# A change to a kernel

A Trainium2 kernel in raw Bass. Each change is traced through the code before it is run; then its result is given, and at the end why.

## The inputs

From the reference program:

~~~python
kernel_name = 'mk_gnn_preln_d4_gnn_r16_48b6d7'
~~~

The reference program's inputs, by name, type and shape:

~~~text
x: float32 [6250, 128]
src: int32 [106250]
dst: int32 [106250]
edge_weight: float32 [106250]
L0_gnn_reaction_features: float32 [3125, 128]
L0_gnn_W: float32 [2, 128, 128]
L0_gnn_att: float32 [2, 256]
L0_gnn_bias: float32 [2, 128]
L0_gnn_gamma: float32 [2, 128]
L0_gnn_beta: float32 [2, 128]
L1_gnn_mW1: float32 [256, 128]
L1_gnn_mb1: float32 [128]
L1_gnn_mW2: float32 [128, 128]
L1_gnn_mb2: float32 [128]
L1_gnn_uW1: float32 [256, 128]
L1_gnn_ub1: float32 [128]
L1_gnn_uW2: float32 [128, 128]
L1_gnn_ub2: float32 [128]
L2_gnn_W_src: float32 [128, 128]
L2_gnn_b_src: float32 [128]
L2_gnn_W_dst: float32 [128, 128]
L2_gnn_b_dst: float32 [128]
L2_gnn_W1a: float32 [128, 128]
L2_gnn_W1b: float32 [128, 128]
L2_gnn_b1: float32 [128]
L2_gnn_W2: float32 [128, 128]
L2_gnn_b2: float32 [128]
L2_gnn_W3: float32 [128, 128]
L2_gnn_b3: float32 [128]
L2_gnn_ln_g: float32 [128]
L2_gnn_ln_b: float32 [128]
L2_gnn_Wg1a: float32 [128, 128]
L2_gnn_Wg1b: float32 [128, 128]
L2_gnn_bg1: float32 [128]
L2_gnn_Wg2: float32 [128, 1]
L2_gnn_bg2: float32 [1]
L2_gnn_W_out: float32 [128, 128]
L2_gnn_b_out: float32 [128]
L3_gnn_W1: float32 [128, 128]
L3_gnn_a_src1: float32 [4, 32]
L3_gnn_a_dst1: float32 [4, 32]
L3_gnn_b1: float32 [128]
L3_gnn_W2: float32 [128, 128]
L3_gnn_a_src2: float32 [4, 32]
L3_gnn_a_dst2: float32 [4, 32]
L3_gnn_b2: float32 [128]
~~~

## The kernel

This version passes the check below. Parts that the changes do not touch are left out, as marked.

~~~python
from collections import namedtuple
from contextlib import ExitStack
import numpy as np
import concourse.bass as bass
from concourse import mybir
F32 = mybir.dt.float32
I32 = mybir.dt.int32
BF16 = mybir.dt.bfloat16
ALU = mybir.AluOpType
ACT = mybir.ActivationFunctionType
AX = mybir.AxisListType
N = 6250
# ... lines 13 to 26 left out
NT = 4 * NG
# ... lines 28 to 32 left out
TW = 132
# ... lines 34 to 49 left out
ORDER = "abafcdee"
TURNS = {"a": NG, "b": NG, "f": NG, "c": NG, "d": NG, "e": NO}
KEPT = {"a": 0, "b": 48, "f": 16, "c": 16, "d": 0, "e": 32}
RING = {"a": 8, "b": 4, "f": 4, "c": 4, "d": 4, "e": 4}
# ... lines 54 to 58 left out
def raised_before(p):
    at = Signals(*(CREDIT + SORTED.get(n, 0) + sum(TURNS[k] * RAISED[k].get(n, 0) for k in ORDER[:p]) for n in NAMES))
    ring = [sum((128 if k == "e" else 64) * len(range(s, TURNS[k], RING[k])) for k in ORDER[:p] if s < RING[k])
            for s in range(8)]
    return at, ring
def kept_before(p):
    return sum(KEPT[k] * (TURNS[k] // 4) for k in ORDER[:p])
# ... lines 66 to 75 left out
def build(nc, a, out):
    ctx = ExitStack()
    dram = lambda n, s, d=F32: nc.dram_tensor(n, s, d, kind="Internal").ap()
    sb = lambda n, s, d=F32: ctx.enter_context(nc.sbuf_tensor(n, s, d))
    sem = lambda n: ctx.enter_context(nc.semaphore(n))
    with ctx:
        recd = [dram(f"pieces{o}", (PIECES + 128, 2 * SLOTS)) for o in range(2)]
        tab = {w: dram(f"tab{w}", (NB * 128, w)) for w in (TW, TW3, 128, 256)}
# ... lines 84 to 109 left out
        s_met = sem("met")
        met = {}
# ... lines 112 to 129 left out
        def rows_of(table, b0, n, w):
            return table[b0 * 128:(b0 + n) * 128, 0:w].rearrange("(b p) c -> p b c", p=128)
# ... lines 132 to 142 left out
        s_ring = [sem(f"ring{r}") for r in range(8)]
# ... lines 144 to 406 left out
            own(ve, "ve", ve.tensor_scalar(cbi[0:NB, o:o + 1], PS[0:NB, 0, 480 + o:481 + o], 255.0, None, ALU.add))
            own(ve, "ve", ve.tensor_scalar(cbi[0:NB, o:o + 1], cbi[0:NB, o:o + 1], 8, None, ALU.arith_shift_right))
            ve.tensor_copy(cbq[0:NB, o:o + 1], cbi[0:NB, o:o + 1]).then_inc(s_cq, 1)
            ve.wait_ge(s_bq, o + 1)
            own(ve, "ve", ve.tensor_copy(bsq[0:NB, o:o + 1], PS[0:NB, 0, 490 + o:491 + o]))
            ve.tensor_scalar(from_, io464[0:NB, :], bsq[0:NB, o:o + 1], None, ALU.is_ge).then_inc(s_bc, 1)
            ve.wait_ge(s_bl, o + 1)
            ve.tensor_scalar(BLK[0:1, o, :], PS[0:1, 4 + o, 0:NT // 2], -1.0, None, ALU.add).then_inc(s_blr, 1)
        def ordered_pe(pe, o):
            if o == 1:
                pe.wait_ge(s_blr, 2)
            pe.wait_ge(s_rec[o], 16)
            for w in range(2):
                for c in range(8):
                    piece = LD[o].rearrange("p (c s w) -> p c s w", c=8, w=2)[:, c, :, w]
                    mm = pe.matmul(PS[:, 4 * o + 2 * w + c // 4, 116 * (c % 4):116 * (c % 4) + 116], piece, ident[0:116, 0:116],
                                   start=True, stop=True)
            mm.then_inc(s_back, 1)
        def ordered_ve(ve, o):
            ve.wait_ge(s_back, o + 1)
            half = lambda v: v.rearrange("p (h t) -> p h t", h=2)
            named, weight = (PS[:, 4 * o + 2 * w:4 * o + 2 * w + 2, 0:NT // 2] for w in (o, 1 - o))
            own(ve, "ve", ve.tensor_scalar(half(gi), named, -1.0, None, ALU.add))
            ve.tensor_copy(half(WGT[:, o, :]), weight)
            ve.tensor_scalar(gl, gi, 127, None, ALU.bitwise_and).then_inc(s_sorted, 1)
            ve.wait_ge(s_sorted, o + 1)
            ve.tensor_tensor(LOW[:, o, :], gl, gi, ALU.min)
            own(ve, "ve", ve.tensor_scalar(go, gi, 7, None, ALU.arith_shift_right))
            own(ve, "ve", ve.scalar_tensor_tensor(gi, go, 0.0, spread, ALU.is_lt, ALU.mult))
            own(ve, "ve", ve.tensor_tensor(IDX[:, o, :], go, gi, ALU.add))
            if o == 1:
                own(ve, "ve", ve.tensor_scalar(IDX[:, 2, :], IDX[:, 1, :], RF - 1, None, ALU.min))
        def load_x_sp(sp):
            sp.wait_ge(s_x0, 1)
            for b in range(0, NB - 1, 4):
                sp.dma_start(X[:, b:b + 4, :], rows_of(a["x"], b, 4, 128)).then_inc(s_x, 16)
            sp.dma_start(X[0:N - (NB - 1) * 128, NB - 1, :], a["x"][(NB - 1) * 128:N, :]).then_inc(s_x, 16)
        BNN = WK[:, 8000:8294].rearrange("p (b s) -> p b s", s=6)
        MVN = WK[:, 8300:8398].rearrange("p (b s) -> p b s", s=2)
        RSN, PWN, NMN = WK[:, 8400:8449], WK[:, 8450:8499], WK[:, 8500:8549]
        S1, S2, S3 = WK[:, 8550:8599], WK[:, 8600:8649], WK[:, 8650:8699]
        s_var, s_rstd, s_scale, s_normed = sem("var"), sem("rstd"), sem("scale"), sem("normed")
        norms = {"ve": 0, "po": 0, "ac": 0}
        def stats_ve(ve, T, n):
            for b in range(NB):
                last = ve.bn_stats(BNN[:, b, :], T[:, b, 0:128])
            own(ve, "ve", last)
            for b in range(NB):
                last = ve.bn_aggr(MVN[:, b, :], BNN[:, b, :])
            own(ve, "ve", last)
            ve.memset(PWN, -0.5)
            ve.tensor_scalar(RSN, MVN[:, :, 1], EPS, None, ALU.add).then_inc(s_var, 1)
            ve.wait_ge(s_rstd, n)
        def stats_po(po, n):
            po.wait_ge(s_var, n)
            po.tensor_tensor(RSN, RSN, PWN, ALU.pow).then_inc(s_rstd, 1)
        def norm_ve(ve, n, k):
            stats_ve(ve, X, n)
            ve.scalar_tensor_tensor(NMN, MVN[:, :, 0], -1.0, RSN, ALU.mult, ALU.mult).then_inc(s_scale, 1)
        def norm_ac(ac, k):
            ac.wait_ge(s_scale, k)
            for b in range(NB):
                last = ac.activation(H[:, b, :], X[:, b, :], ACT.Relu, bias=NMN[:, b:b + 1], scale=RSN[:, b:b + 1])
            last.then_inc(s_normed, 1)
        def blocks(eng, o, g, n=2):
            _, v = nc.values_load_multi_w_load_instructions(
                BLK[0:1, o, bass.ds(g * n, n)], engines=[eng.engine], min_val=0, max_val=NB - 1,
                skip_runtime_bounds_check_because="node numbers are below 6250, so blocks are below 49")
            return v
        def four(g):
            return slice(g * 4, g * 4 + 4) if isinstance(g, int) else bass.ds(g * 4, 4)
        def low(o, g):
# ... lines 479 to 492 stand in the diff
        TB = [B2[:, 3300 + 768 * i:4068 + 768 * i] for i in range(4)]
        TBt, TBo = [t[:, 0:256].bitcast(BF16) for t in TB], [t[:, 256:768] for t in TB]
        TBu = [t[:, 256:768].bitcast(BF16).rearrange("p (n two) -> p n two", two=2)[:, :, 1] for t in TB]
        TBb = [B2[0:15, 6400 + 256 * i:6656 + 256 * i].bitcast(BF16) for i in range(4)]
        s_kh, s_kp, s_kt = sem("k_onehot"), sem("k_turned"), sem("k_read")
        s_kb, s_kn = sem("k_bits"), sem("k_bits_read")
        s_kd = [sem(f"k_kept{i}") for i in range(4)]
        s_k0 = [sem(f"k_kept0{i}") for i in range(4)]
        kat = lambda o: CREDIT + NG * (1 - o)
        def kept(eng, o, g, r):
            if g >= 4:
                if o:
                    eng.wait_ge(s_kd[r % 4], kept_before(1) + 48 * (g // 4))
                else:
                    eng.wait_ge(s_k0[r % 4], 32 * (g // 4))
        def streamed(eng, p, g, r):
            base, n = kept_before(p), KEPT[ORDER[p]]
            eng.wait_ge(s_kd[r % 4], base + n * (g // 4 + 1) if isinstance(g, int) else (g - r % 4) * (n // 4) + (base + n))
        def stream_sp(sp, p, o, ST):
            at, ring = raised_before(p)
            for g in range(NG):
                sp.wait_ge(S.ag, at.ag + g - 3)
                sp.dma_start(ST[:, g % 4, :], oht[o][g]).then_inc(s_kd[g % 4], 16)
        def split_ve(ve, part, whole, tmp):
            own(ve, "ve", ve.tensor_copy(part(0), whole))
            own(ve, "ve", ve.tensor_tensor(tmp, whole, part(0), ALU.subtract))
            own(ve, "ve", ve.tensor_copy(part(1), tmp))
            own(ve, "ve", ve.tensor_tensor(part(2), tmp, part(1), ALU.subtract))
        def bits_ve(ve):
            own(ve, "ve", ve.tensor_copy(pidi, pidx))
            for k in range(7):
                last = ve.tensor_scalar(bti[:, k:k + 1], pidi, k, 1, ALU.arith_shift_right, ALU.bitwise_and)
            own(ve, "ve", last)
            ve.tensor_copy(BITS[:, 0:7], bti)
            ve.tensor_copy(BITS[:, 7:14], bti)
            ve.memset(BITS[:, 14:15], 1.0)
            own(ve, "ve", ve.tensor_scalar(bbi, pidx, 7.0, None, ALU.is_ge))
            own(ve, "ve", ve.tensor_scalar(bsc, bbi, -2.0, 1.0, ALU.mult, ALU.add))
        def bits_pe(pe, o, g, r, OT, bank, n):
            pe.wait_ge(s_kt, kat(o) + g + 1)
            pe.wait_ge(s_kn, kat(o) + g + 1 - n)
            pe.matmul(PS[0:15, bank + r % n, :], BITS[:, 0:15], OT[r % 4], start=True, stop=True).then_inc(s_kb, 1)
        def bits_ac(ac, o, g, r, TO, bank, n):
            ac.wait_ge(s_kb, kat(o) + g + 1)
            ac.activation(TO[r % 4], PS[0:15, bank + r % n, :], ACT.Identity, bias=bbi[0:15, :],
                          scale=bsc[0:15, :]).then_inc(s_kn, 1)
        def k_ve(ve, g, r):
            kept(ve, 0, g, r)
            ve.tensor_tensor(TBo[r % 4].rearrange("p (k n) -> p k n", n=128), io4, low(0, g),
                             ALU.is_equal).then_inc(s_kh, 1)
        def k_pe(pe, g, r):
            pe.wait_ge(s_kh, CREDIT + g + 1)
            pe.wait_ge(s_kt, kat(0) + g - 1)
            for k in range(4):
                t = pe.transpose(PS[:, r % 2, 64 * k:64 * k + 64].bitcast(BF16), TBu[r % 4][:, 128 * k:128 * k + 128], identb)
            t.then_inc(s_kp, 1)
        def k_ac(ac, g, r):
            kept(ac, 0, g, r)
            ac.wait_ge(s_kp, CREDIT + g + 1)
            ac.activation(TBt[r % 4], PS[:, r % 2, 0:256].bitcast(BF16), ACT.Copy).then_inc(s_kt, 1)
        def k1_sp(sp):
            for g in range(NG):
                sp.wait_ge(s_kn, kat(1) + g + 1)
                sp.dma_start(oht[1][g, :, 0:256].bitcast(BF16), bTBt[g % 4]).then_inc(s_kd[g % 4], 16)
                sp.dma_start(oht[1][g, :, 256:768], bOH[:, g % 8, :, :].rearrange("p k n -> p (k n)")).then_inc(s_kd[g % 4], 16)
                sp.dma_start(bitd[1][g], bTBb[g % 4]).then_inc(s_kd[g % 4], 16)
            for i in range(4):
                sp.wait_ge(s_kd[i], kept_before(2))
        def f_sp(sp, p):
            at, ring = raised_before(p)
            for g in range(NG):
                sp.wait_ge(S.ag, at.ag + g - 3)
                sp.dma_start(fST[:, g % 4, :], oht[1][g]).then_inc(s_kd[g % 4], 16)
            for i in range(4):
                sp.wait_ge(s_k0[i], 32 * (NG // 4))
        fa = [[WK[:, 0:7900], 0], [B2[:, 200:NB * 260], 0]]
        aG, aOH, aVA, aXR, aOT = room(fa, 8, 4, TW), room(fa, 8, 4, 128), room(fa, NT), room(fa, 4, 4, 128), room(fa, 4, 512)
        aN1, aR = room(fa, 512), room(fa, 2, 4, 133)
        aTM, aE, aLR, aOLD, aT2 = room(fa, 2), room(fa, 4), room(fa, 4), room(fa, 2, 2), room(fa, 2, 2)
        aY, aDD, aEX, aEW, aNB = room(fa, 4, 2, 3), room(fa, 8, 6), room(fa, 8, 6), room(fa, 2, 4), room(fa, 1)
        aSF = B2[:, 0:NB * 2]
        as2 = PS[:, 5, 0:8].rearrange("p (k c) -> p k c", c=2)
        aAG = lambda r, k: PS[:, 6 + r % 2, 256 * k:256 * k + 130]
        def a_po(po, p):
            meet(po)
# ... lines 578 to 585 stand in the diff
                m, e, x, f, w = turn(j, u, 3), turn(j, u, 5), turn(j, u, 8), turn(j, u, 0), turn(j, u, 6)
                if m:
                    gm, rm = m
                    qm, ym = rm % 2, rm % 4
                    vm = blocks(ve, 0, gm)
                    ve.wait_ge(S.m5, at.m5 + gm)
                    ve.wait_ge(S.xt, at.xt + gm + 1)
                    ve.tensor_reduce(aTM, PS[:, qm:qm + 1, :].rearrange("p b (q n) -> p (b q) n", n=256),
                                     AX.X, ALU.max).then_inc(S.tm, 1)
                if x:
                    gx, rx = x
                    vx = blocks(ve, 0, gx)
                    ve.wait_ge(S.ag, at.ag + gx + 1)
                    ve.wait_ge(S.xb, at.xb + gx)
                    d = accf[:, bass.ds(vx[0] * 133, 129)]
                    i = ve.scalar_tensor_tensor(d, d, aEX[:, rx, 4:5], aAG(rx, 0)[:, 0:129], ALU.mult, ALU.add)
                    if l == 0:
                        b = nvf[:, bass.ds(vx[0] * 12 + 6, 1)]
                        i = ve.tensor_tensor(b, b, aAG(rx, 0)[:, 129:130], ALU.add)
                    i.then_inc(S.xa, 1)
                if m:
                    ve.wait_ge(S.tm, at.tm + gm + 1)
                    mx = aSF[:, bass.ds(vm[0] * 2 + 1, 1)]
                    ve.tensor_copy(aOLD[:, 0, 0:1], mx)
                    ve.tensor_copy(aY[:, ym, 0, 1:2], aSF[:, bass.ds(vm[0] * 2, 1)])
                    ve.tensor_tensor(mx, mx, aTM[:, 0:1], ALU.max).then_inc(S.m1, 1)
                if x:
                    ve.wait_ge(S.xa, at.xa + gx + 1)
                    d = accf[:, bass.ds(vx[1] * 133, 129)]
                    i = ve.scalar_tensor_tensor(d, d, aEX[:, rx, 5:6], aAG(rx, 1)[:, 0:129], ALU.mult, ALU.add)
                    if l == 0:
                        b = nvf[:, bass.ds(vx[1] * 12 + 6, 1)]
                        i = ve.tensor_tensor(b, b, aAG(rx, 1)[:, 129:130], ALU.add)
                    i.then_inc(S.xb, 1)
                if f:
                    gf, rf = f
                    ve.tensor_tensor(aOH[:, rf, :, :], io4, low(0, gf), ALU.is_equal).then_inc(S.oh, 1)
                if w:
                    gw, rw = w
                    qw = rw % 2
                    we = WGT[:, 0, four(gw)]
                    ve.wait_ge(S.ex, at.ex + gw + 1)
                    ve.tensor_tensor(aEW[:, qw, :], aEX[:, rw, 0:4], we, ALU.mult).then_inc(S.p3, 1)
                    ve.tensor_copy(aR[:, qw, :, 128], aEX[:, rw, 0:4])
                    ve.scalar_tensor_tensor(aR[:, qw, :, 129], we, -1.0, we, ALU.mult, ALU.max)
                if m:
                    ve.wait_ge(S.m1, at.m1 + gm + 1)
                    mx = aSF[:, bass.ds(vm[1] * 2 + 1, 1)]
                    ve.tensor_copy(aOLD[:, 1, 0:1], mx)
                    ve.tensor_copy(aY[:, ym, 1, 1:2], aSF[:, bass.ds(vm[1] * 2, 1)])
                    ve.tensor_tensor(mx, mx, aTM[:, 1:2], ALU.max).then_inc(S.m2, 1)
                if w:
                    ve.wait_ge(S.p3, at.p3 + gw + 1)
                    ve.tensor_tensor(aR[:, qw, :, 0:128], aG[:, rw, :, 0:128],
                                     aEW[:, qw, :].unsqueeze(2).broadcast_to([128, 4, 128]), ALU.mult).then_inc(S.r, 1)
                if e:
                    ge, re_ = e
                    ve.wait_ge(S.s2, at.s2 + ge + 1)
                    ve.wait_ge(S.p2, at.p2 + ge)
                    ve.tensor_tensor(aE, aG[:, re_, :, 128], as2[:, :, 0], ALU.add).then_inc(S.e1, 1)
                if m:
                    ve.wait_ge(S.m2, at.m2 + gm + 1)
                    ve.tensor_tensor(aOLD[:, :, 1], aOLD[:, :, 0], aTM, ALU.max).then_inc(S.m3, 1)
                if e:
                    ve.wait_ge(S.e1, at.e1 + ge + 1)
                    ve.scalar_tensor_tensor(aLR, aE, 0.2, aE, ALU.mult, ALU.max).then_inc(S.e2, 1)
                if m:
                    ve.wait_ge(S.m3, at.m3 + gm + 1)
                    ve.tensor_tensor(aT2, aOLD, aY[:, ym, :, 1:2].broadcast_to([128, 2, 2]), ALU.add).then_inc(S.m4, 1)
                if e:
                    ve.wait_ge(S.e2, at.e2 + ge + 1)
                    ve.tensor_tensor(aE, aLR, as2[:, :, 1], ALU.subtract).then_inc(S.e3, 1)
# ... lines 658 to 673 left out
        def a_ac(ac, p):
            at, ring = raised_before(p)
            def body(j, u):
                if f := turn(j, u, 1):
# ... lines 678 to 682 left out
                    ac.wait_ge(s_ring[r], landed(g, r, 8, ring[r]))
                    ac.wait_ge(S.xt, at.xt + g - 3)
                    ac.wait_ge(S.n1, at.n1 + g + 1)
                    for k in range(4):
                        i = ac.activation(aXR[:, r % 4, k, :], aN1[:, 128 * k:128 * k + 128], ACT.Identity,
                                          bias=aG[:, r, k, 128:129])
# ... lines 689 to 739 left out
        bG, bOH, bOT, bR = room(fb, 4, 4, TW), room(fb, 8, 4, 128), room(fb, 2, 512), room(fb, 2, 4, 133)
# ... lines 741 to 774 left out
        def b_po(po, p):
            at, ring = raised_before(p)
            for g in range(NG):
                po.wait_ge(S.r, at.r + g - 3)
                rows_po(po, p, 2, tab[TW], bG, g)
        def b_ve(ve, p):
            at, ring = raised_before(p)
            def body(j, u):
                if f := turn(j, u, 6):
                    add_ve(ve, at, 1, *f, AGb)
                if f := turn(j, u, 4):
                    g, r = f
                    q = r % 2
                    w2 = WGT[:, 1, four(g)]
                    ve.wait_ge(S.ex, at.ex + g + 1)
                    ve.wait_ge(S.ag, at.ag + g - 1)
                    ve.scalar_tensor_tensor(bR[:, q, :, 128], w2, -1.0, w2, ALU.mult, ALU.max)
                    ve.tensor_tensor(bEW[:, q, :], bEX[:, r % 4, :], w2, ALU.mult).then_inc(S.p3, 1)
                    ve.wait_ge(S.p3, at.p3 + g + 1)
                    ve.tensor_tensor(bR[:, q, :, 0:128], bG[:, r % 4, :, 0:128],
                                     bEW[:, q, :].unsqueeze(2).broadcast_to([128, 4, 128]), ALU.mult).then_inc(S.r, 1)
                if f := turn(j, u, 3):
                    g, r = f
                    q = r % 2
                    ve.wait_ge(s_ring[r % 4], landed(g, r, 4, ring[r % 4]))
                    ve.wait_ge(S.sv, at.sv + g + 1)
                    ve.wait_ge(S.ex, at.ex + g - 1)
                    ve.tensor_tensor(bE[:, q, :], bG[:, r % 4, :, 128], PS[:, 2 + q, 0:4], ALU.add).then_inc(S.e1, 1)
                    ve.tensor_scalar(bVA[:, q, :], LOW[:, 1, four(g)], 0.0, None, ALU.is_ge).then_inc(S.va, 1)
                    ve.wait_ge(S.e1, at.e1 + g + 1)
                    ve.scalar_tensor_tensor(bLR[:, q, :], bE[:, q, :], 0.2, bE[:, q, :], ALU.mult,
                                            ALU.max).then_inc(S.e2, 1)
                    ve.wait_ge(S.e2, at.e2 + g + 1)
                    ve.tensor_tensor(bE[:, q, :], bLR[:, q, :], bG[:, r % 4, :, 129], ALU.subtract).then_inc(S.e3, 1)
                    ve.wait_ge(S.va, at.va + g + 1)
                    ve.wait_ge(S.e3, at.e3 + g + 1)
                    ve.tensor_tensor(bDD[:, q, :], bE[:, q, :], bVA[:, q, :], ALU.mult).then_inc(S.p2, 1)
                if f := turn(j, u, 0):
                    kept(ve, 1, *f)
                    onehot_ve(ve, at, 1, *f, bOH)
            sweep(6, body)
        def b_ac(ac, p):
            at, ring = raised_before(p)
            def body(j, u):
                if f := turn(j, u, 3):
                    g, r = f
                    ac.wait_ge(S.p2, at.p2 + g + 1)
                    ac.wait_ge(S.r, at.r + g - 3)
                    ac.activation(bEX[:, r % 4, :], bDD[:, r % 2, :], ACT.Exp).then_inc(S.ex, 1)
                if f := turn(j, u, 1):
                    g, r = f
                    kept(ac, 1, g, r)
                    ac.wait_ge(S.pt, at.pt + g + 1)
                    ac.activation(bTBt[r % 4], PS[:, r % 2, :], ACT.Copy).then_inc(s_kt, 1)
                    turned_ac(ac, at, g, r, bOT, r % 2)
                if f := turn(j, u, 2):
                    bits_ac(ac, 1, *f, bTBb, 6, 2)
            sweep(3, body)
        def b_pe(pe, p):
            at, ring = raised_before(p)
            def body(j, u):
                if f := turn(j, u, 2):
                    bits_pe(pe, 1, *f, bTBt, 6, 2)
                if f := turn(j, u, 5):
                    sum_pe(pe, at, *f, bOH, bR, AGb, 2)
                if f := turn(j, u, 2):
                    g, r = f
                    v = blocks(pe, 1, g)
                    pe.wait_ge(S.ot, at.ot + g + 1)
                    pe.wait_ge(S.p2, at.p2 + g - 1)
                    for k in range(4):
                        mm = pe.matmul(PS[:, 2 + r % 2, k:k + 1], bOT[:, r % 2, 128 * k:128 * k + 128],
                                       B2[:, bass.ds(v[k // 2], 1)], start=True, stop=True)
                    mm.then_inc(S.sv, 1)
                if f := turn(j, u, 1):
                    turn_pe(pe, at, *f, bOH, f[1] % 2, 2)
            sweep(5, body)
        fST = B2[:, 200:200 + 4 * 768].rearrange("p (r c) -> p r c", r=4)
        fSTt = fST.rearrange("p r c -> p (r c)").bitcast(BF16).rearrange("p (r c) -> p r c", r=4)[:, :, 0:512]
        fSTo = fST[:, :, 256:768].rearrange("p r (k n) -> p r k n", k=4)
        BP = B2[:, 0:76].bitcast(BF16)
        def f_po(po, p):
# ... lines 857 to 864 stand in the diff
                if f := turn(j, u, 0):
                    k_ve(ve, *f)
                if f := turn(j, u, 5):
                    add_ve(ve, at, 1, *f, AGb)
                if f := turn(j, u, 3):
                    g, r = f
                    q = r % 2
                    w2 = WGT[:, 1, four(g)]
                    ve.wait_ge(S.ex, at.ex + g + 1)
                    ve.wait_ge(S.ag, at.ag + g - 1)
                    ve.scalar_tensor_tensor(bR[:, q, :, 128], w2, -1.0, w2, ALU.mult, ALU.max)
                    ve.tensor_tensor(bEW[:, q, :], bEX[:, r % 4, :], w2, ALU.mult).then_inc(S.p3, 1)
                    ve.wait_ge(S.p3, at.p3 + g + 1)
                    ve.tensor_tensor(bR[:, q, :, 0:128], bG[:, r % 4, :, 0:128],
                                     bEW[:, q, :].unsqueeze(2).broadcast_to([128, 4, 128]), ALU.mult).then_inc(S.r, 1)
                if f := turn(j, u, 2):
                    g, r = f
                    q = r % 2
                    ve.wait_ge(s_ring[r % 4], landed(g, r, 4, ring[r % 4]))
                    ve.wait_ge(S.sv, at.sv + g + 1)
                    ve.wait_ge(S.ex, at.ex + g - 1)
                    ve.tensor_tensor(bE[:, q, :], bG[:, r % 4, :, 128], PS[:, 2 + q, 0:4], ALU.add).then_inc(S.e1, 1)
                    ve.tensor_scalar(bVA[:, q, :], LOW[:, 1, four(g)], 0.0, None, ALU.is_ge).then_inc(S.va, 1)
                    ve.wait_ge(S.e1, at.e1 + g + 1)
                    ve.scalar_tensor_tensor(bLR[:, q, :], bE[:, q, :], 0.2, bE[:, q, :], ALU.mult,
                                            ALU.max).then_inc(S.e2, 1)
                    ve.wait_ge(S.e2, at.e2 + g + 1)
                    ve.tensor_tensor(bE[:, q, :], bLR[:, q, :], bG[:, r % 4, :, 129], ALU.subtract).then_inc(S.e3, 1)
                    ve.wait_ge(S.va, at.va + g + 1)
                    ve.wait_ge(S.e3, at.e3 + g + 1)
                    ve.tensor_tensor(bDD[:, q, :], bE[:, q, :], bVA[:, q, :], ALU.mult).then_inc(S.p2, 1)
            sweep(5, body)
        def f_ac(ac, p):
            at, ring = raised_before(p)
            def body(j, u):
                if f := turn(j, u, 2):
                    g, r = f
                    ac.wait_ge(S.p2, at.p2 + g + 1)
                    ac.wait_ge(S.r, at.r + g - 3)
                    ac.activation(bEX[:, r % 4, :], bDD[:, r % 2, :], ACT.Exp).then_inc(S.ex, 1)
                if f := turn(j, u, 1):
                    k_ac(ac, *f)
                if f := turn(j, u, 2):
                    g, r = f
                    bits_ac(ac, 0, g, r, TBb, 6, 2)
                    ac.wait_ge(s_kn, kat(0) + g + 1)
                    ac.dma_start(oht[0][g], TB[r % 4]).then_inc(s_k0[r % 4], 16)
                    ac.dma_start(bitd[0][g], TBb[r % 4]).then_inc(s_k0[r % 4], 16)
            sweep(2, body)
        def f_pe(pe, p):
            at, ring = raised_before(p)
            def body(j, u):
                if f := turn(j, u, 2):
                    bits_pe(pe, 0, *f, TBt, 6, 2)
                if f := turn(j, u, 1):
                    k_pe(pe, *f)
                if f := turn(j, u, 4):
                    sum_pe(pe, at, f[0], f[1] % 4, fSTo, bR, AGb, 2)
                if f := turn(j, u, 1):
                    g, r = f
                    v = blocks(pe, 1, g)
                    streamed(pe, p, g, r)
                    pe.wait_ge(S.p2, at.p2 + g - 1)
                    for k in range(4):
                        for i in range(3):
                            mm = pe.matmul(PS[:, 2 + r % 2, k:k + 1], fSTt[:, r % 4, 128 * k:128 * k + 128],
                                           BP[:, bass.ds(v[k // 2] * 3 + i, 1)], start=i == 0, stop=i == 2)
                    mm.then_inc(S.sv, 1)
            sweep(4, body)
        fc = [[WK[:, 0:8704], 0]]
        cG, cR, cZ = room(fc, 4, 4, 128), room(fc, 2, 4, 133), room(fc, 2, 512)
        cST = room(fc, 4, 768)
        cSTt = cST.rearrange("p r c -> p (r c)").bitcast(BF16).rearrange("p (r c) -> p r c", r=4)[:, :, 0:512]
        cSTo = cST[:, :, 256:768].rearrange("p r (k n) -> p r k n", k=4)
        SQP = B2[:, 0:NB * 192].bitcast(BF16)
        def c_po(po, p):
            meet(po)
# ... lines 942 to 949 stand in the diff
                if f := turn(j, u, 4):
                    add_ve(ve, at, 0, *f, AGb)
                if f := turn(j, u, 2):
                    g, r = f
                    ve.wait_ge(s_ring[r % 4], landed(g, r, 4, ring[r % 4]))
                    ve.wait_ge(S.sv, at.sv + g + 1)
                    ve.wait_ge(S.r, at.r + g - 1)
                    ve.tensor_tensor(cZ[:, r % 2, :], PS[:, 2 + r % 2, :],
                                     cG[:, r % 4, :, :].rearrange("p k d -> p (k d)"), ALU.add).then_inc(S.z, 1)
            own(ve, "ve", ve.memset(cR[:, :, :, 128], 1.0))
            meet(ve)
            sweep(4, body)
        def c_ac(ac, p):
            at, ring = raised_before(p)
            def body(j, u):
                if f := turn(j, u, 2):
                    g, r = f
                    ac.wait_ge(S.z, at.z + g + 1)
                    ac.wait_ge(S.ag, at.ag + g - 1)
                    ac.activation(cR[:, r % 2, :, 0:128], cZ[:, r % 2, :].rearrange("p (k d) -> p k d", d=128),
                                  ACT.Relu).then_inc(S.r, 1)
            meet(ac)
            sweep(2, body)
        def c_pe(pe, p):
            at, ring = raised_before(p)
            def body(j, u):
                if f := turn(j, u, 3):
                    sum_pe(pe, at, f[0], f[1] % 4, cSTo, cR, AGb, 2)
                if f := turn(j, u, 1):
                    g, r = f
                    v = blocks(pe, 0, g)
                    streamed(pe, p, g, r)
                    pe.wait_ge(S.z, at.z + g - 1)
                    for k in range(4):
                        for i in range(3):
                            mm = pe.matmul(PS[:, 2 + r % 2, 128 * k:128 * k + 128], cSTt[:, r % 4, 128 * k:128 * k + 128],
                                           SQP[:, bass.ds(v[k // 2] * 384 + 128 * i, 128)], start=i == 0, stop=i == 2)
                    mm.then_inc(S.sv, 1)
            meet(pe)
            sweep(3, body)
        fd = [[WK[:, 0:8704], 0]]
        dOH, dOT, dR, dH2, dZ3 = room(fd, 8, 4, 128), room(fd, 2, 512), room(fd, 2, 4, 133), room(fd, 512), room(fd, 2, 512)
        dBN, dMV = room(fd, 2, 4, 6), room(fd, 2, 4, 2)
        dVE, dRS, dTH, dGW, dGT, dNM, dGL = (room(fd, 2, 4) for _ in range(7))
        dPW = room(fd, 4)
        hf, xf = flat(H[:, :, :]), flat(X[:, :, :])
        dG = hf[:, 0:4096].rearrange("p (r k d) -> p r k d", r=4, k=4)
        dZ = hf[:, 4096:6144].rearrange("p (a b) -> p a b", a=2)
        dHG = xf[:, 0:1024].rearrange("p (a b) -> p a b", a=2)
        dGG = xf[:, 1024:2048].rearrange("p (a b) -> p a b", a=2)
        dGP = xf[:, 2048:2560].rearrange("p (k d) -> p k d", d=128)
        dWG = xf[:, 2560:2688]
        by128 = lambda v: v.rearrange("p (k d) -> p k d", d=128)
        AGd = lambda r, k: PS[:, 6, 256 * k:256 * k + 129]
        W2, W3, Wo = WT[:, 0:128], WT[:, 128:256], WT[:, 256:384]
        b3b, gb, bb, bob = (WT[:, 384 + 128 * i:512 + 128 * i] for i in range(4))
        b2c, bg2 = WT[:, 897:898], WT[:, 898:899]
        def d_po(po, p):
            at, ring = raised_before(p)
            meet(po)
            for j in range(NG + 6):
                if j >= 6:
                    g = j - 6
                    po.wait_ge(S.mv, at.mv + g + 1)
                    po.wait_ge(S.r, at.r + g - 1)
                    po.tensor_tensor(dRS[:, g % 2, :], dVE[:, g % 2, :], dPW, ALU.pow).then_inc(S.rs, 1)
                if j < NG:
                    po.wait_ge(S.z, at.z + j - 3)
                    rows_po(po, p, 0, tab[256], dG, j)
        def d_ve(ve, p):
            at, ring = raised_before(p)
            def body(j, u):
# ... lines 1022 to 1024 left out
                if x := turn(j, u, 3):
                    g, r = x
                    ve.wait_ge(s_ring[r % 4], landed(g, r, 4, ring[r % 4]))
# ... lines 1028 to 1113 left out
                                          bias=dNM[:, q, k:k + 1], scale=dGW[:, q, k:k + 1])
                    i.then_inc(S.r, 1)
            meet(ac)
            sweep(7, body)
        def d_pe(pe, p):
            at, ring = raised_before(p)
            def body(j, u):
                if f := turn(j, u, 6):
                    g, r = f
                    pe.wait_ge(S.h2, at.h2 + g + 1)
                    for k in range(4):
                        mm = pe.matmul(PS[:, 5, 128 * k:128 * k + 128], dH2[:, 128 * k:128 * k + 128], W3, start=True,
                                       stop=True)
                    mm.then_inc(S.p3, 1)
                if f := turn(j, u, 1):
                    turn_pe(pe, at, *f, dOH, 0, 1)
                if f := turn(j, u, 8):
                    sum_pe(pe, at, *f, dOH, dR, AGd, 1)
                if f := turn(j, u, 5):
                    g, r = f
                    pe.wait_ge(S.h1, at.h1 + g + 1)
                    pe.wait_ge(S.z3, at.z3 + g)
                    pe.matmul(PS[:, 5, :], W2, dHG[:, r % 2, 0:512], start=True, stop=True).then_inc(S.q2, 1)
                if f := turn(j, u, 4):
                    g, r = f
                    pe.wait_ge(S.z, at.z + g + 1)
                    pe.wait_ge(S.h1, at.h1 + g)
                    for k in range(4):
                        t = pe.transpose(PS[:, 3, 128 * k:128 * k + 128], dZ[:, r % 2, 256 * k:256 * k + 128], ident[:, :])
                    t.then_inc(S.zt, 1)
                if f := turn(j, u, 2):
                    g, r = f
                    v = blocks(pe, 0, g)
                    pe.wait_ge(S.ot, at.ot + g + 1)
                    pe.wait_ge(S.z, at.z + g)
                    for k in range(4):
                        mm = pe.matmul(PS[:, 1 + k // 2, 256 * (k % 2):256 * (k % 2) + 256],
                                       dOT[:, r % 2, 128 * k:128 * k + 128], B2[:, bass.ds(v[k // 2] * 256, 256)],
                                       start=True, stop=True)
                    mm.then_inc(S.sv, 1)
            meet(pe)
            sweep(8, body)
        eMX = WK[:, 2048:2048 + 36 * (NO + 1)]
        eMXg = eMX.rearrange("p (g h c) -> p g h c", h=4, c=9)
        eM2 = eMXg[:, :, :, 1:9].rearrange("p g h (i w) -> p g h i w", w=2)
        eEP = WK[:, 6260:6260 + 4 * 464].rearrange("p (h t) -> p h t", h=4)
        eEDT = B2[:, 7370:7370 + NB * 6].bitcast(BF16)
        eSEL = B2[0:27, 9832:10088].bitcast(BF16).rearrange("p (h n) -> p h n", h=4)
        eB9 = B2[:, 7744:7744 + 18 * NO].bitcast(BF16)
        eB9g = eB9.rearrange("p (g h c) -> p g h c", h=4, c=9)
        eSL = B2[:, 7664:7664 + 56].bitcast(BF16).rearrange("p (h c) -> p h c", h=4)
        eONE, eBF, eBB, eBO = B2[:, 10090:10218], B2[:, 10220:10684], B2[:, 10690:11154], B2[:, 11160:11624]
        eEQ, eSFT = eBF, B2[:, 11630:12654]
        fe = [[hf, 0], [B2[:, 400:7358], 0], [B2[:, 10090:NB * 260], 0], [WK[:, 0:2048], 0]]
        eST = room(fe, 4, 2, 768)
        eSTt = eST.rearrange("p a b c -> p (a b c)").bitcast(BF16).rearrange("p (a b c) -> p a b c", a=4, b=2)[:, :, :, 0:512]
        eSTo = eST[:, :, :, 256:768]
        eG = room(fe, 4, 8, TW3)
        eGb = eG.rearrange("p a b c -> p (a b c)").bitcast(BF16).rearrange("p (a b c) -> p a b c", a=4, b=8)
        eR = room(fe, 2, 8, 133)
        eET = room(fe, 2048)[0:27, :].bitcast(BF16).rearrange("p (a b) -> p a b", a=4)
        eT2, eL = room(fe, 4, 4, 2), room(fe, 4, 4, 2)
        eLi = eL.rearrange("p h i c -> p i h c")
        eD1, eY3 = room(fe, 4, 4), room(fe, 48).bitcast(BF16).rearrange("p (a i s h) -> p a i s h", a=2, i=4, s=3)
        eS2, eE, eLR = room(fe, 8, 2, 4), room(fe, 8, 4), room(fe, 8, 4)
        eDD, eEX = room(fe, 4, 48), room(fe, 4, 48)
        es2 = PS[:, 5, 0:192].rearrange("p (k c s h) -> p k c s h", k=8, c=2, s=3)
        eAG = lambda i: PS[:, 6 + i // 2, 256 * (i % 2):256 * (i % 2) + 132]
        def run(start, n):
            return slice(start, start + n) if isinstance(start, int) else bass.ds(start, n)
        def came(eng, g, r, ring):
            eng.wait_ge(s_ring[r], ring[r] + 128 * (g // 4 + 1) if isinstance(g, int) else (g - r) * 32 + (ring[r] + 128))
        def e_po(po, p, o):
# ... lines 1187 to 1200 stand in the diff
        def e_sp(sp, p, o):
            at, ring = raised_before(p)
            for g in range(NO):
                sp.wait_ge(S.ag, at.ag + g - 3)
                sp.dma_start(eST[:, g % 4, :, :], oht[o][2 * g:2 * g + 2].rearrange("g p c -> p g c")).then_inc(s_kd[g % 4], 16)
                sp.dma_start(eET[12:27, g % 4, :].rearrange("p (g c) -> p g c", g=2),
                             bitd[o][2 * g:2 * g + 2].rearrange("g p c -> p g c")).then_inc(s_kd[g % 4], 16)
        def e_ve(ve, p, o):
            at, ring = raised_before(p)
            def peak(g, s):
                b, i = 2 * (s % 2), s // 2
                ve.wait_ge(S.xt, at.xt + 4 * g + s + 1)
                ve.tensor_reduce(eM2[:, g, b:b + 2, 2 * i:2 * i + 2, 1] if isinstance(g, int)
                                 else eM2[:, bass.ds(g, 1), b:b + 2, 2 * i:2 * i + 2, 1].rearrange("p o h i -> p (o h) i"),
                                 PS[:, b:b + 2, :].rearrange("p b (q n) -> p b q n", n=256), AX.X,
                                 ALU.max).then_inc(S.tm, 1)
            def add(v, g, r, i):
                d = accf[:, bass.ds(v[i] * 133, 132)]
                d4 = d.rearrange("p (h c) -> p h c", c=33)
                f4 = eEX[:, r, 32 + 4 * i:36 + 4 * i].unsqueeze(2).broadcast_to([128, 4, 33])
                ve.wait_ge(S.xb, at.xb + 4 * g + i)
                ve.tensor_tensor(d4, d4, f4, ALU.mult).then_inc(S.xc, 1)
                ve.wait_ge(S.xc, at.xc + 4 * g + i + 1)
                ve.tensor_tensor(d, d, eAG(i), ALU.add).then_inc(S.xb, 1)
            def body(j, u):
                m, e, x = turn(j, u, 1, NO, UO), turn(j, u, 2, NO, UO), turn(j, u, 4, NO, UO)
                if m:
                    gm, rm = m
                    qm = rm % 2
                    peak(gm, 0)
                if x:
                    gx, rx = x
                    vx = blocks(ve, o, gx, 4)
                    ve.wait_ge(S.ag, at.ag + gx + 1)
                    add(vx, gx, rx, 0)
                    add(vx, gx, rx, 1)
                if m:
                    peak(gm, 1)
                if e:
                    ge, re_ = e
                    ve.wait_ge(S.p2, at.p2 + ge)
                    ve.wait_ge(S.s2, at.s2 + ge + 1)
                    ve.tensor_reduce(eS2.rearrange("p k c h -> p (k c) h"),
                                     es2.rearrange("p k c s h -> p (k c) h s"), AX.X, ALU.add).then_inc(S.e1, 1)
                if x:
                    add(vx, gx, rx, 2)
                if e:
                    ve.wait_ge(S.e1, at.e1 + ge + 1)
                    ve.tensor_tensor(eE, eG[:, re_, :, 132:136], eS2[:, :, 0, :], ALU.add).then_inc(S.e2, 1)
                    ve.wait_ge(S.e2, at.e2 + ge + 1)
                    ve.scalar_tensor_tensor(eLR, eE, 0.2, eE, ALU.mult, ALU.max).then_inc(S.e3, 1)
                if x:
                    add(vx, gx, rx, 3)
                if e:
                    ve.wait_ge(S.e3, at.e3 + ge + 1)
                    ve.tensor_tensor(eE, eLR, eS2[:, :, 1, :], ALU.subtract).then_inc(S.p3, 1)
                if m:
                    peak(gm, 2)
                if e:
                    ve.wait_ge(S.p3, at.p3 + ge + 1)
                    ve.tensor_scalar(eDD[:, re_, 0:32].rearrange("p (k h) -> p k h", h=4), eE, 0.0, None,
                                     ALU.min).then_inc(S.p2, 1)
                if m:
                    peak(gm, 3)
                    g4 = 4 * gm if isinstance(gm, int) else gm * 4
                    g36 = 36 * gm if isinstance(gm, int) else gm * 36
                    sc = eMX[:, run(g36, 36)]
                    ve.wait_ge(S.ns, at.ns + gm)
                    ve.wait_ge(S.tm, at.tm + 4 * gm + 4)
                    ve.tensor_tensor_scan(sc, eB9[:, run(g36, 36)], sc, 0.0, ALU.add, ALU.max).then_inc(S.m1, 1)
                    ve.wait_ge(S.m1, at.m1 + gm + 1)
                    mx = sc.rearrange("p (h c) -> p h c", c=9)
# ... lines 1273 to 1393 left out
        TS0 = [WK[:, 2048 + 4 * TW * i:2048 + 4 * TW * (i + 1)].rearrange("p (b c) -> p b c", c=TW) for i in range(4)]
# ... lines 1395 to 1401 left out
        def l0_sp(sp, l):
# ... lines 1403 to 1413 left out
            for i in range(NGR):
                b0, n = GROUPS[i]
                sp.wait_ge(s_ts, N0 * l + i + 1)
                sp.dma_start(rows_of(tab[TW], b0, n, TW), TS0[i % 4][:, 0:n, :]).then_inc(s_st[(NGR * l + i) % 4], 16)
# ... lines 1418 to 1500 left out
        def l0_mid_sp(sp, l):
            sp.wait_ge(s_eo, l + 1)
            sp.dma_start(rows_of(tab[TW], 0, 25, TW), ACC[:, 0:25, 0:TW]).then_inc(s_eod, 16)
# ... lines 1504 to 1543 left out
        def l1_sp(sp):
# ... lines 1545 to 1550 left out
            for i, (b0, n) in enumerate(GROUPS):
                sp.wait_ge(s_ta1, i + 1)
                sp.dma_start(rows_of(tab[128], b0, n, 128), TS1[i % 4][:, 0:n, :]).then_inc(s_st[(NGR * 2 + i) % 4], 16)
# ... lines 1554 to 1707 left out
        def l2_sp(sp):
# ... lines 1709 to 1717 left out
            for i, (b0, n) in enumerate(GROUPS):
                sp.wait_ge(s_ta2, i + 1)
                sp.dma_start(rows_of(tab[256], b0, n, 256), TS2[i % 4][:, 0:n, :]).then_inc(s_st[(NGR * 3 + i) % 4], 16)
# ... lines 1721 to 1839 left out
        def l3_sp(sp, d):
# ... lines 1841 to 1852 left out
            sp.dma_start(rows_of(tab[TW3], 0, NB, TW3), HN).then_inc(s_st3, 16)
# ... lines 1854 to 2187 left out
~~~

## The check

Each version is built for the chip and then run in the instruction-level simulator with its race detector on. The run must end, and the outputs must be finite and agree with the reference within bounds. A version can fail by a data race, a semaphore race, a deadlock, NaN or inf, wrong values, a read of memory that it has not written, or a refusal by the build. The simulator fills memory that was never written with NaN and refuses most reads of bytes that still belong to an earlier tile. The race detector takes semaphore waits and drains, with what follows from them, as order. Queue order serves between TensorE's matmuls and transposes, except in the row-tile case below; on another engine it does not order a compute instruction's write after an earlier compute instruction's read, whatever the distance. It also counts as data races, when nothing orders them, two engines on one PSUM bank and 32-partition quadrant, reads included; two matmuls from different row tiles of one tiling mode into one bank and quadrant; and two Pool instructions in which different Q7 cores both read or both write the same 16 partitions, the cores being counted from each operand's start partition. A wait on an engine's compute instruction covers its earlier compute instructions. Most reads of SBUF or PSUM bytes last written under another tensor's name are refused, padding included.

## Change 1, to the kernel above

~~~diff
--- before.py
+++ after.py
@@ -479,14 +479,13 @@
             return LOW[:, o, four(g)].unsqueeze(2).broadcast_to([128, 4, 128])
         def landed(g, r, n, base):
             return base + 64 * (g // n + 1) if isinstance(g, int) else (g - r % n) * (64 // n) + (base + 64)
-        def settled(po, p, g, ring):
-            n = RING[ORDER[p]]
-            if g >= 1:
-                po.wait_ge(s_ring[(g - 1) % n], landed(g - 1, (g - 1) % n, n, ring[(g - 1) % n]))
-        def rows_po(po, p, idx, table, G, g):
+        def rows_po(po, p, idx, table, G, g, ring=None):
             n = RING[ORDER[p]]
             for k in range(4):
                 t = 4 * g + k
+                if ring and t >= 2:
+                    b, i = (t - 2) // 4, (t - 2) % 4
+                    po.wait_ge(s_ring[b % n], ring[b % n] + 64 * (b // n) + 16 * (i + 1))
                 po.indirect_dma_start(
                     out=G[:, g % n, k, :], out_offset=None, in_=table,
                     in_offset=bass.IndirectOffsetOnAxis(ap=IDX[:, idx, t:t + 1], axis=0)).then_inc(s_ring[g % n], 16)
@@ -578,8 +577,7 @@
             at, ring = raised_before(p)
             for g in range(NG):
                 po.wait_ge(S.r, at.r + g - 7)
-                settled(po, p, g, ring)
-                rows_po(po, p, 0, tab[TW], aG, g)
+                rows_po(po, p, 0, tab[TW], aG, g, ring)
         def a_ve(ve, p, l):
             at, ring = raised_before(p)
             def body(j, u):
@@ -857,8 +855,7 @@
             at, ring = raised_before(p)
             for g in range(NG):
                 po.wait_ge(S.r, at.r + g - 3)
-                settled(po, p, g, ring)
-                rows_po(po, p, 2, tab[TW], bG, g)
+                rows_po(po, p, 2, tab[TW], bG, g, ring)
         def f_ve(ve, p):
             at, ring = raised_before(p)
             def body(j, u):
@@ -942,8 +939,7 @@
             at, ring = raised_before(p)
             for g in range(NG):
                 po.wait_ge(S.z, at.z + g - 3)
-                settled(po, p, g, ring)
-                rows_po(po, p, 0, tab[128], cG, g)
+                rows_po(po, p, 0, tab[128], cG, g, ring)
         def c_ve(ve, p):
             at, ring = raised_before(p)
             def body(j, u):
@@ -1187,14 +1183,15 @@
             at, ring = raised_before(p)
             meet(po)
             for g in range(NO):
-                if g >= 1:
-                    po.wait_ge(s_ring[(g - 1) % 4], ring[(g - 1) % 4] + 128 * ((g - 1) // 4 + 1))
                 for i in range(2):
                     po.wait_ge(S.r, at.r + 2 * g - 7 + i)
                     if i == 1:
                         po.wait_ge(S.z, at.z + g - 3)
                     for k in range(4 * i, 4 * i + 4):
                         t = 8 * g + k
+                        if t >= 2:
+                            b, n = (t - 2) // 8, (t - 2) % 8
+                            po.wait_ge(s_ring[b % 4], ring[b % 4] + 128 * (b // 4) + 16 * (n + 1))
                         po.indirect_dma_start(
                             out=eG[:, g % 4, k, :], out_offset=None, in_=tab[TW3],
                             in_offset=bass.IndirectOffsetOnAxis(ap=IDX[:, o, t:t + 1], axis=0)).then_inc(s_ring[g % 4], 16)
~~~

### Trace

1. The hunks in order.
 - Hunk 1 deletes `settled` and gives `rows_po` a `ring=None` parameter. With `ring` given, each gather t >= 2 is preceded by a wait on `s_ring[b % n]` with a value in steps of 16.
 - Hunk 2 (`a_po`) drops the `settled` call and passes `ring`: table `tab[TW]`, buffer `aG`, 8 slots.
 - Hunk 3 (`f_po`) does the same for `bG`, 4 slots, index 2.
 - Hunk 4 (`c_po`) does the same for `cG`, `tab[128]`, 4 slots.
 - Hunk 5 (`e_po`) drops the per-group wait on 128 and adds a wait before each gather t >= 2. It touches `eG` and `s_ring[0..3]`. No shape, bank or buffer moves anywhere.

2. Names and operands. In `rows_po`, `n = RING[ORDER[p]]` is set before its use, and `b, i` are plain integers. `ring` is the list of eight bases from `raised_before`, which is non-empty and therefore true, even when all its bases are 0. In `e_po`, `n` is a new local and `k` is the loop variable. `b_po` and `d_po` call without `ring`, so they issue as before. `NT // 2` is 464, as `io464`, `h t` and `4 * 464` show, so `NG` is 232 and `NO` is 116. Nothing here stops the build.

3. Arithmetic of the new values, phase a, n = 8.
 - Gather t = 2: b = 0, i = 0, so the wait is `s_ring[0] >= ring[0] + 16`.
 - t = 3: i = 1, value +32. t = 4: i = 2, value +48. t = 5: i = 3, value +64.
 - t = 6: b = 1, i = 0, so `s_ring[1] >= ring[1] + 16`.
 - Middle, t = 202: index 200, b = 50, i = 0, slot 2, value `ring[2] + 64 * 6 + 16` = +400. Slot 2 had groups 2, 10, ..., 42 before it, six groups, 384. It agrees.
 - Later, t = 463: index 461, b = 115, i = 1, slot 3, value +64 * 14 + 32. Slot 3 had 3, 11, ..., 107, fourteen groups. It agrees.
 Every wait names a count that already issued gathers can supply.

4. Can a wait hang? Before gather t, gathers 0 to t-1 have been issued by the same Pool program, and the wait asks only for those up to t-2. The total issued increments on the slot are never below the target. The `S.r` wait is unchanged and stands before the gathers as earlier. In `e_po`, t = 2 asks `ring[0] + 16` after two issued gathers, and t = 9 asks `ring[0] + 128` after all eight of group 0. No cycle arises, so deadlock is out.

5. Does the target identify the gather it is meant for? Take t = 2 in phase a. Gathers 0 and 1 have both been issued with `.then_inc(s_ring[g % n], 16)` and g = 0, so both raise `s_ring[0]`. Nothing has waited for either. The wait is for +16. Gather 1's sixteen increments alone can meet it, gather 0's can, or a mixture of the two. The Trainium skill's page "DMA: Bandwidth & Descriptors" says that each of the up to 16 engines posts its own +1 as its share lands, that DMAs through one queue do not complete in order, and that two DMAs in flight on one semaphore can fill each other's count. It asks for one semaphore per in-flight slot. So the Pool queue's issue order supplies no completion order here.

6. Does an earlier wait narrow it later? At t = 3 the wait is +32, with gathers 0, 1 and 2 issued. If gather 1 met the +16 wait, then 0 and 2 remain and either can supply the next 16. At t = 4 the target is +48 with four gathers issued on `s_ring[0]`, 64 possible. Again any three of the four suffice. At t = 5 the target is +64 with exactly four gathers of group 0 raising slot 0; gather 4 raises slot 1. That wait can be met only by all four. So three of the four waits per group are ambiguous and the fourth is sound.

7. Was this also in the code before? There `settled` waited for `landed(g - 1, ...)`, that is base + 64 * ((g-1)//n + 1), before any gather of group g. All increments of that slot issued so far were needed to reach the value. The readers' waits through `landed` and `came` likewise ask for whole multiples of 64 or 128. The new values 16, 32 and 48 within a slot are the first ring targets that fewer than all outstanding increments can meet.

8. Phases f and c, n = 4. In f, t = 2 waits `s_ring[0] >= ring[0] + 16` with two gathers in flight on it. Does the previous phase still have gathers on slot 0? `S.r >= at.r - 3` at g = 0 means groups 0 to 112 of b were consumed, slot 0's last among them. The base is therefore settled and only the within-group ambiguity remains. Phase c begins its gathers after `meet(po)` and has the same three ambiguous waits per group.

9. Phase e. Group 0 issues k = 0..7, all on `s_ring[0]`. At t = 2 the target is +16 with 32 possible, and at t = 8 it is +112 with 128 possible. Seven of the eight targets per group are ambiguous, and t = 9 is sound.

10. Do wrong data follow? `ve.wait_ge(s_ring[r % 4], landed(...))` in f and c and `came` in e still need the full count of the group. In a, `ac.wait_ge(s_ring[r], landed(g, r, 8, ring[r]))` does too. Could the next turn's gathers fill that count early? Group g + 8 in a needs `S.r >= at.r + g + 1`, and `S.r` follows group g's multiplication reading `aG[:, rw, ...]`, so it is after the landing wait. In f, `S.r` at g + 1 closes it for four slots; in c, `S.z` does, being raised by the operation that reads `cG`. In e the middle of the consumer code is left out, but the gates `S.r` and `S.z` are not altered. Destinations are distinct `[:, g % n, k, :]`, so no overlap inside a group. Values stay right.

11. Weighing. Reader waits, totals, buffers and operands hold, so NaN, wrong values and data races are not indicated. The throttle waits at +16, +32 and +48 can be met by different gathers' increments on every schedule, beginning at t = 2 of phase a. A detector that checks which increments may satisfy a wait should report a semaphore race there, before any output is compared. The remaining doubt is whether the detector treats gathers on one Pool queue as ordered increments; the forecast is that it does not.

Verdict before the run: it fails with a semaphore race (chance of passing: 12 in 100).

### Result

The version failed with a semaphore race.

~~~text
SemaphoreRace: Pool (I-1073) waits for semaphore $147 ring0 >= 16, which can be met by Pool (I-1067) (incremented it to 16) and also by Pool (I-1070) (incremented it to 32): on hardware the wait may pass after either.
~~~

## Trying a fix

Step 5 found it: Pool I-1073, gather t = 2 of phase a, wants ring0 >= 16, and gathers 0 (I-1067) and 1 (I-1070) both raise it. Waiting only before even gathers, for everything issued through t - 1, cures `rows_po` and `e_po` with two still outstanding.

~~~diff
--- before.py
+++ after.py
@@ -484,6 +484,6 @@
             for k in range(4):
                 t = 4 * g + k
-                if ring and t >= 2:
-                    b, i = (t - 2) // 4, (t - 2) % 4
+                if ring and t >= 2 and t % 2 == 0:
+                    b, i = (t - 1) // 4, (t - 1) % 4
                     po.wait_ge(s_ring[b % n], ring[b % n] + 64 * (b // n) + 16 * (i + 1))
                 po.indirect_dma_start(
@@ -1190,6 +1190,6 @@
                     for k in range(4 * i, 4 * i + 4):
                         t = 8 * g + k
-                        if t >= 2:
-                            b, n = (t - 2) // 8, (t - 2) % 8
+                        if t >= 2 and t % 2 == 0:
+                            b, n = (t - 1) // 8, (t - 1) % 8
                             po.wait_ge(s_ring[b % 4], ring[b % 4] + 128 * (b // 4) + 16 * (n + 1))
                         po.indirect_dma_start(
~~~

Targets become base + 32 and + 64 in phases a, f and c, and + 32, 64, 96 and 128 in e. Each equals all increments issued so far on its slot, so no other gather can stand in. The wait at k = 0 restates the old whole-group wait, so all its order returns. Later increments follow the wait, and only issued gathers are awaited, so no deadlock arises. The left-out lines carry the small remaining risk. Chance of passing: 94 in 100.

The patched version passed the check.

The run confirms the forecast: the even-gather waits pass the check, though not on a chip. This cures the fault, since each target now needs every increment issued so far on its slot, in phases a, f, c and e. At most two gathers stay outstanding, as the change allowed. It gives up the sliding window: each pair must land before the next starts. No hunk was tested alone.

## Why change 1 failed

A wait for at least a count on a shared semaphore identifies its DMAs only when every increment that it does not count is ordered after the wait, or after the increments that it counts. Gather 1's increment is ordered neither after the wait for 16 nor after gather 0's. The message reports this case, and the DMA page of the Trainium skill gives the reason: two DMAs in flight on one semaphore can fill each other's count. Before the change, `settled` and the group wait in `e_po` asked for whole groups.

A chip's wait could pass early too. But the printed readers wait for full multiples of 64 through `landed`, and slot reuse waits on `S.r` or `S.z`, so an early pass would likely harm no data. The readers in phase e are partly left out, and no run on a chip is shown.

The trace in hindsight. The forecast was right, by the real cause. Step 5 decided it.

Step 8 is false in "groups 0 to 112 of b were consumed". `ORDER = "abafcdee"` puts the second "a" right before "f". The groups consumed are therefore 0 to 228 of "a", with 8 slots. Slot 0's last group, 224, is still covered, and the conclusion stands.

The result settles step 11's doubt: gathers on one Pool queue do not count as ordered increments. The ambiguous waits of f, c and e in steps 8 and 9 were not reported, since the message names one wait only. The patched version moves them too and passes, but no run tested them apart. Step 10 on phase e rests partly on left-out lines.

To carry over. When a throttle on in-flight DMAs is made finer, compare each wait's target with all increments already issued on that semaphore. If fewer than all of them can meet it, and those left over are not ordered after the ones it counts, the wait names no particular DMA.
